# A change to a kernel

A Trainium2 kernel in raw Bass. Each change is traced through the code before it is run; then its result is given, and at the end why.

## The inputs

From the reference program:

~~~python
kernel_name = 'mk_metaformer_d1_conv_nchw384_r2_16ce35'
~~~

The reference program's inputs, by name, type and shape:

~~~text
x: float32 [16, 192, 32, 32]
L0_conv_temperature: float32 [8, 1, 1]
L0_conv_qkv_w: float32 [576, 192]
L0_conv_qkv_b: float32 [576]
L0_conv_proj_w: float32 [192, 192]
L0_conv_proj_b: float32 [192]
L0_ffn_gate_w: float32 [192, 4]
L0_ffn_gate_b: float32 [4]
L0_ffn_w1: float32 [4, 192, 768]
L0_ffn_b1: float32 [4, 768]
L0_ffn_w2: float32 [4, 768, 192]
L0_ffn_b2: float32 [4, 192]
~~~

## The kernel

This version passes the check below. Parts that the changes do not touch are left out, as marked.

~~~python
from contextlib import ExitStack
import concourse.bass as bass
from concourse import mybir
F32 = mybir.dt.float32
F16 = mybir.dt.float16
I32 = mybir.dt.int32
ALU = mybir.AluOpType
ACT = mybir.ActivationFunctionType
AX = mybir.AxisListType
B, C, NTOK = 16, 192, 1024
NH, HD = 8, 24
P = 128
HC = C // 2
NT = NTOK // P
HALF = 512
QKV = 3 * C
QCOLS = QKV // 2
WCOLS = QKV + C
WJ = WCOLS // HC
WSCALE = 64.0
OSCALE = 16.0
NE, HID = 4, 4 * C
NK = HID // P
WPIECES = 5
WUNIT = 12
EXP_RANGE = 60.0
KROWS = 4 * HD
GH = NH // 2
UNITS = NH * NT
PRING = 8
QRING = 2
LN1_EPS, LN2_EPS, NORM_EPS = 1e-6, 1e-5, 1e-12
MAGIC = 1597463007.0
PRODUCTS = [(0, 0, P), (1, 1, P), (2, 2, P), (0, 3, P), (1, 4, 64)]
class Steps:
    def __init__(self, eng, sem, base=0):
        self.eng, self.sem, self.base, self.n = eng, sem, base, 0
    def mark(self, ins):
        ins.then_inc(self.sem, 1)
        self.n += 1
        return self.n
    def wait(self, n):
        self.eng.wait_ge(self.sem, self.base + n)
    def now(self, ins):
        self.wait(self.mark(ins))
def rsqrt(eng, steps, v, y, t, part):
    if part == 0:
        rsqrt_guess(eng, steps, v, y, t)
    steps.now(eng.scalar_tensor_tensor(t, y, -0.5, y, ALU.mult, ALU.mult))
    steps.now(eng.tensor_tensor(t, t, v, ALU.mult))
    steps.now(eng.scalar_tensor_tensor(y, t, 1.5, y, ALU.add, ALU.mult))
def rsqrt_guess(eng, steps, v, y, t):
    steps.now(eng.tensor_scalar(t.bitcast(I32), v.bitcast(I32), 1, None, ALU.logical_shift_right))
    steps.now(eng.tensor_scalar(y.bitcast(I32), t.bitcast(I32), -1.0, MAGIC, ALU.mult, ALU.add))
def mean_and_var(eng, steps, stats, mean, var, t, eps, done=None):
    steps.mark(eng.tensor_tensor(mean, stats[:, :, 1], stats[:, :, 4], ALU.add))
    steps.mark(eng.tensor_tensor(t, stats[:, :, 1], stats[:, :, 4], ALU.subtract))
    steps.now(eng.tensor_tensor(var, stats[:, :, 2], stats[:, :, 5], ALU.add))
    steps.mark(eng.tensor_scalar(mean, mean, 0.5, 0.0, ALU.mult, ALU.add))
    steps.mark(eng.tensor_scalar(t, t, 0.5, 0.0, ALU.mult, ALU.add))
    steps.now(eng.tensor_scalar(var, var, 1.0 / C, eps, ALU.mult, ALU.add))
    steps.now(eng.tensor_tensor(t, t, t, ALU.mult))
    last = eng.tensor_tensor(var, var, t, ALU.add)
    if done is None:
        steps.now(last)
    else:
        last.then_inc(done, 1)
class Mlp:
    def __init__(self, nc, ctx):
        def sb(name, shape, dt=F32):
            return ctx.enter_context(nc.sbuf_tensor(name, shape, dt))
        even = sb("even", [P, 2 * NH * NTOK], F16)
        self.w1 = even[:, 0:NE * 5 * HID].rearrange("p (e s n) -> p e s n", e=NE, s=5)
        self.stacks_even = even[0:KROWS, :].rearrange("p (a h n) -> p a h n", a=2, h=NH)
        heads = sb("heads", [P, NE * 2 * NK * C], F16)
        nqk = NT * 2 * C
        self.w2 = heads[:, :].rearrange("p (e s k c) -> p e s k c", e=NE, s=2, k=NK)
        self.qk = heads[:, 0:2 * nqk].bitcast(F32).rearrange("p (t h d) -> p t h d", t=NT, h=2 * NH)
        self.qk_split = heads[:, 2 * nqk:2 * nqk + QRING * 8 * C].rearrange("p (r h a d) -> p r h a d", r=QRING, a=4, d=HD)
        tokens = sb("tokens", [P, 2 * NTOK + NT * C])
        self.stage1 = tokens[:, 0:3 * HID].rearrange("p (s n) -> p s n", s=3)
        self.stage2 = tokens[:, 3 * HID:3 * HID + NK * C].rearrange("p (k c) -> p k c", k=NK)
        self.x_in = tokens[0:HC, 0:2 * NTOK].rearrange("p (k n) -> p k n", k=2)
        self.x_tok = tokens[:, 2 * NTOK:].rearrange("p (t c) -> p t c", t=NT)
        self.stage_g = sb("stage_g", [P, 3, NE])
        self.stage_b = sb("stage_b", [NE * NK, P])
        self.bias2 = sb("bias2", [P, NE, C])
        self.bias_g = sb("bias_g", [P, NE])
        self.s_bl = ctx.enter_context(nc.semaphore("m_b_load"))
        self.s_load = ctx.enter_context(nc.semaphore("m_w_load"))
        self.s_split = ctx.enter_context(nc.semaphore("m_w_split"))
    def load_small(self, dma, gate_w, gate_b, b1, b2):
        for s, (lo, hi) in enumerate(((0, P), (P, C), (64, C))):
            dma(self.stage_g[0:hi - lo, s, :], gate_w[lo:hi, :]).then_inc(self.s_bl, 16)
        dma(self.stage_g[64:P, 1, :], gate_w[0:64, :]).then_inc(self.s_bl, 16)
        dma(self.stage_b[:, :], b1.rearrange("e (k p) -> (e k) p", p=P)).then_inc(self.s_bl, 16)
        dma(self.bias2[:, :, :], b2.rearrange("(a e) c -> a e c", a=1).to_broadcast([P, NE, C])).then_inc(self.s_bl, 16)
        dma(self.bias_g[:, :], gate_b.rearrange("(a e) -> a e", a=1).to_broadcast([P, NE])).then_inc(self.s_bl, 16)
    def load_expert(self, sp, e, w1, w2):
        for s, (lo, hi, at) in enumerate(((0, P, 0), (P, C, 0), (64, C, 0))):
            sp.dma_start(self.stage1[at:at + hi - lo, s, :], w1[e, lo:hi, :]).then_inc(self.s_load, 16)
        sp.dma_start(self.stage1[64:P, 1, :], w1[e, 0:64, :]).then_inc(self.s_load, 16)
        sp.dma_start(self.stage2[:, :, :], w2[e].rearrange("(k p) c -> p k c", p=P)).then_inc(self.s_load, 16)
    def split_piece(self, dve, e, i):
# ... lines 105 to 107 left out
        if i < 2:
            dst, src = ((w1[:, e, 0:3, :], a[:, :, :]), (w2[:, e, 0, :, :], b[:, :, :]))[i]
            dve.tensor_scalar(dst, src, WSCALE, None, ALU.mult).then_inc(self.s_split, 1)
            return
        if i == 2:
            dve.wait_ge(self.s_split, WPIECES * e + 2)
        src, hi, lo = ((a[:, 0, :], w1[:, e, 0, :], w1[:, e, 3, :]),
                       (a[0:64, 1, :], w1[0:64, e, 1, :], w1[0:64, e, 4, :]),
                       (b[:, :, :], w2[:, e, 0, :, :], w2[:, e, 1, :, :]))[i - 2]
        dve.scalar_tensor_tensor(lo, src, WSCALE, hi, ALU.mult, ALU.subtract).then_inc(self.s_split, 1)
def post_order():
    out = []
    for r in range(NT + 2):
        out += [(k, r - lag) for lag, k in enumerate("abc") if 0 <= r - lag < NT]
    return out
X_UNITS = tuple(range(NT))
ROUNDS = tuple(range(13, 63, 5))
EARLY_POST = tuple(range(6, 12))
POST_SLOTS = [(3, 4)] * (NT - 1) + [(4,), (3, 4), (0,)]
def unit_jobs():
    post = iter(post_order())
    jobs = {u: [] for u in range(UNITS)}
    for t, u in enumerate(X_UNITS):
        jobs[u].append(("x", t))
    for u in EARLY_POST:
        jobs[u].append(next(post))
    jobs[ROUNDS[0] - 1].append(("n", 0))
    for r, u in enumerate(ROUNDS):
        if r < NT:
            jobs[u].append(("u", r))
            jobs[u + 1].append(("v", r))
        if r >= 2:
            jobs[u + 1].append(("q", r - 2))
            jobs[u + 3].append(("k", r - 2))
        if r + 1 < NT:
            jobs[u + 2].append(("n", r + 1))
        for v in POST_SLOTS[r]:
            jobs[u + v].append(next(post))
    assert next(post, None) is None and jobs[ROUNDS[NT + 1] + 3][-1] == ("k", NT - 1)
    return jobs
JOBS = unit_jobs()
PRE_STEPS = 63
POST_STEPS = NT
def has_pre(img):
    return not isinstance(img, int) or img + 1 < B
def has_post(img):
    return not isinstance(img, int) or img >= 1
def jobs_at(img, u):
    return [(k, t) for k, t in JOBS.get(u, []) if (has_post(img) if k in "abc" else has_pre(img))]
def jobs_of(img):
    return [j for u in range(UNITS) for j in jobs_at(img, u)]
def on_scalar(img, kind):
    if isinstance(img, int) and img == -1:
        return kind in "qkn"
    if isinstance(img, int) and img == B:
        return kind == "b"
    return kind in "qn"
def count(img, jobs, scalar=None):
    return sum(scalar is None or on_scalar(img, k) == scalar for k, _ in jobs)
def jobs_before(img, scalar=None):
    if isinstance(img, int) and img <= 1 or isinstance(img, int) and img == B:
        return sum(count(i, jobs_of(i), scalar) for i in range(-1, img))
    return jobs_before(1, scalar) + count(2, jobs_of(2), scalar) * (img - 1)
def attention_phase(nc, ctx, mlp, mlp_args, x, temp, qkv_w, qkv_b, proj_w, proj_b, x1_tokens):
    def sb(name, shape, dt=F32):
        return ctx.enter_context(nc.sbuf_tensor(name, shape, dt))
    def sem(name):
        return ctx.enter_context(nc.semaphore(name))
    x_img = x.rearrange("b (k c) h w -> b c k (h w)", k=2)
    x1_img = x1_tokens.rearrange("(b t p) c -> b p t c", p=P, t=NT)
    ident = sb("ident", [P, P])
    ident16 = sb("ident16", [P, P], F16)
    w_all = sb("w_all", [P, 5, WCOLS], F16)
    bias_qkv = sb("bias_qkv", [P, QKV])
    bias_proj = sb("bias_proj", [P, C])
    temps = sb("temps", [P, NH])
    shift = sb("shift", [P, 2, NH])
    x_in, x_tok = mlp.x_in, mlp.x_tok
    x_res = sb("x_res", [P, 2, NT, C])
    stats = sb("stats", [P, NT, 6])
    mean = sb("mean", [P, NT])
    var = sb("var", [P, NT])
    rstd = sb("rstd", [P, NT])
    tmp8 = sb("tmp8", [P, NT])
    xn = sb("xn", [P, C])
    xn_split = sb("xn_split", [P, 2, 2 * C], F16)
    xn_t = sb("xn_t", [P, 2, 3, P], F16)
    qk, qk_split = mlp.qk, mlp.qk_split
    qk_sq = sb("qk_sq", [P, 2 * NH, HD])
    sumsq = sb("sumsq", [P, NT, 2 * NH])
    inv_norm = sb("inv_norm", [P, NT, 2 * NH])
    minus_half = sb("minus_half", [P, 2 * NH])
    v_aug = sb("v_aug", [P, 2, NT, NH, 32])
    stacks = [mlp.stacks_even, sb("stacks_odd", [KROWS, 2, NH, NTOK], F16)]
    probs = sb("probs", [P, PRING, NTOK])
    o_sb = sb("o_sb", [P, 2, 2, NTOK])
    o_norm = sb("o_norm", [P, 2, C])
    o_rec = sb("o_rec", [P, NH])
    o_split = sb("o_split", [P, 2, 2 * C], F16)
    o_t = sb("o_t", [P, 2, 3, P], F16)
    x1 = sb("x1", [P, NT, C])
    flat = probs[:, :, :].rearrange("p r n -> p (r n)")
    nsrc = WJ * 2 * C
    w_src = flat[0:HC, 0:nsrc].rearrange("p (j c) -> p j c", j=WJ)
    w_f32 = flat[:, nsrc:nsrc + 3 * WCOLS].rearrange("p (s n) -> p s n", s=3)
    ps_s = ctx.enter_context(nc.psum_tensor("ps_s", [P, 2, 2, HALF], F32))
    ps_o = ctx.enter_context(nc.psum_tensor("ps_o", [P, 2, HALF], F32))
    ps_m = ctx.enter_context(nc.psum_tensor("ps_m", [P, 2, HALF], F32))
    s_const = sem("s_const")
    s_zero = sem("s_zero")
    s_x1_free = sem("s_x1_free")
    s_wload = sem("s_wload")
    s_bload = sem("s_bload")
    s_wt = sem("s_wt")
    s_wt_free = sem("s_wt_free")
    s_setup = sem("s_setup")
    s_x = sem("s_x")
    with nc.Block() as block:
        @block.sync
        def _(sp):
            wv = qkv_w.rearrange("(j r) c -> r j c", r=HC)
            wp = proj_w.rearrange("(j r) c -> r j c", r=HC)
            for lo in (0, C):
                sp.dma_start(w_src[:, 0:6, lo:lo + C], wv).then_inc(s_wload, 16)
                sp.dma_start(w_src[:, 6:WJ, lo:lo + C], wp).then_inc(s_wload, 16)
            sp.dma_start(x_in[:, :, :], x_img[0]).then_inc(s_x, 16)
            sp.dma_start(bias_qkv[:, :], qkv_b.rearrange("(a n) -> a n", a=1).to_broadcast([P, QKV])).then_inc(s_bload, 16)
            sp.dma_start(bias_proj[:, :], proj_b.rearrange("(a n) -> a n", a=1).to_broadcast([P, C])).then_inc(s_bload, 16)
            sp.dma_start(temps[:, :], temp.rearrange("h a b -> (a b) h").to_broadcast([P, NH])).then_inc(s_bload, 16)
        @block.scalar
        def _(act):
            gate_w, gate_b, w1, b1, w2, b2 = mlp_args
            mlp.load_small(act.dma_start, gate_w, gate_b, b1, b2)
        @block.gpsimd
        def _(pool):
            pool.memset(ident[:, :], 0.0).then_inc(s_zero, 1)
            pool.memset(ident16[:, :], 0.0).then_inc(s_zero, 1)
            pool.wait_ge(s_zero, 2)
            for m in (ident, ident16):
                pool.affine_select(out=m[:, :], in_=m[:, :], compare_op=ALU.not_equal, fill=1.0, base=0,
                                   pattern=[[-1, P]], channel_multiplier=1).then_inc(s_const, 1)
            own = Steps(pool, s_const, 2)
            own.now(pool.memset(v_aug[:, :, :, :, HD:HD + 1], 1.0 / OSCALE))
            own.now(pool.memset(v_aug[:, :, :, :, HD + 1:32], 0.0))
            pool.memset(x1[:, 0, 0:1], 0.0).then_inc(s_x1_free, 16)
        @block.tensor
        def _(pe):
            pe.wait_ge(s_const, 1)
            pe.wait_ge(s_wload, 64)
            n = 0
            for s, lo in ((0, 0), (1, P), (2, 64)):
                for j in range(WJ):
                    if n >= 2:
                        pe.wait_ge(s_wt_free, n - 1)
                    pe.transpose(ps_m[:, n % 2, 0:HC], w_src[:, j, lo:lo + P], ident[0:HC, 0:HC]).then_inc(s_wt, 1)
                    n += 1
        @block.vector
        def _(dve):
            st = Steps(dve, s_setup)
            n = 0
            for s in range(3):
                for j in range(WJ):
                    dve.wait_ge(s_wt, n + 1)
                    dve.tensor_scalar(w_f32[:, s, j * HC:(j + 1) * HC], ps_m[:, n % 2, 0:HC], WSCALE, None,
                                      ALU.mult).then_inc(s_wt_free, 1)
                    n += 1
            dve.wait_ge(s_wt_free, n)
            st.now(dve.tensor_copy(w_all[:, 0:3, :], w_f32))
            st.now(dve.tensor_tensor(w_all[:, 3, :], w_f32[:, 0, :], w_all[:, 0, :], ALU.subtract))
            st.now(dve.tensor_tensor(w_all[0:64, 4, :], w_f32[0:64, 1, :], w_all[0:64, 1, :], ALU.subtract))
            dve.wait_ge(s_bload, 48)
            st.now(dve.memset(minus_half[:, :], -0.5))
            st.now(dve.tensor_scalar(shift[:, 0, :], temps[:, :], -1.0, None, ALU.mult))
            st.now(dve.tensor_tensor(shift[:, 1, :], shift[:, 0, :], temps[:, :], ALU.max))
            st.now(dve.tensor_scalar(shift[:, 0, :], shift[:, 1, :], -EXP_RANGE, 0.0, ALU.add, ALU.max))
            st.now(dve.tensor_scalar(shift[:, 1, :], shift[:, 0, :], -1.0, None, ALU.mult))
    s_job = sem("s_job")
    s_job_done = sem("s_job_done")
    s_job_act = sem("s_job_act")
    s_xn = sem("s_xn")
    s_qk = sem("s_qk")
    s_scores = sem("s_scores")
    s_probs = sem("s_probs")
    s_pv = sem("s_pv")
    s_o = sem("s_o")
    s_pre = sem("s_pre")
    s_var = sem("s_var")
    s_rstd = sem("s_rstd")
# ... lines 296 to 300 left out
    def wait_taken(eng, img, job):
        n = job if isinstance(job, int) else jobs_of(img).index(job)
        if n < 0:
            img, n = img - 1, n + len(jobs_of(img - 1))
        scalar = on_scalar(img, jobs_of(img)[n][0])
        eng.wait_ge(s_job_act if scalar else s_job_done,
                    jobs_before(img, scalar) + count(img, jobs_of(img)[:n + 1], scalar))
    def job_bank(img, n):
        if isinstance(img, int) and img == B and n % 6 >= 2:
            return ps_s[:, (n % 6 - 2) // 2, n % 2, :]
        return ps_m[:, n % 2, :]
    def sp_image(sp, img):
        if not isinstance(img, int) or img + 2 < B:
            sp.wait_ge(s_job, jobs_before(img) + jobs_of(img).index(("x", NT - 1)) + 1)
            nxt = img + 2 if isinstance(img, int) else (img + 2) % B
            sp.dma_start(x_in[:, :, :], x_img[nxt]).then_inc(s_x, 16)
        if isinstance(img, int) and img == B - 1:
            sp.wait_ge(s_job, jobs_before(B - 1))
            sp.wait_ge(s_x, 16 * (B + 1))
            sp.wait_ge(s_xn, NT * B)
            sp.wait_ge(s_res, B)
            for e in range(NE):
                if e:
                    sp.wait_ge(mlp.s_split, WPIECES * e)
                mlp.load_expert(sp, e, mlp_args[2], mlp_args[4])
        if has_post(img):
            wait_taken(sp, img, ("c", NT - 1))
            sp.dma_start(x1_img[img - 1], x1[:, :, :]).then_inc(s_x1_free, 16)
    def scores(pe, img, par, u):
        g, m, j = u // (UNITS // 2), u % (UNITS // 2) // GH, u % GH
        h = g * GH + j
        if u == 0:
            last = jobs_of(img - 1)
            for kind in "qk":
                wait_taken(pe, img, last.index((kind, NT - 1)) - len(last))
        if not (isinstance(img, int) and UNITS * img + u < 2):
            pe.wait_ge(s_probs, UNITS * img + (u - 1))
        for f in range(2):
            mm = pe.matmul(ps_s[:, u % 2, f, :], stacks[par][:, 1, h, m * P:(m + 1) * P],
                           stacks[par][:, 0, h, f * HALF:(f + 1) * HALF], start=True, stop=True)
        mm.then_inc(s_scores, 1)
    def pv(pe, img, par, k):
        p, f = k // 2, k % 2
        g, m = p // (UNITS // 4), p % (UNITS // 4) // 2
        if f == 0:
            pe.wait_ge(s_probs, UNITS * img + 2 * p + 2)
        if p % (UNITS // 4) == 0 and not (isinstance(img, int) and img == 0 and g == 0):
            pe.wait_ge(s_o, 4 * img + 2 * g + f - 1)
        for u in (2 * p, 2 * p + 1):
            j = u % GH
            mm = pe.matmul(ps_o[32 * j:32 * j + 32, f, :], v_aug[:, par, m, g * GH + j, :],
                           probs[:, u % PRING, f * HALF:(f + 1) * HALF], start=(m == 0), stop=(m == NT - 1))
        mm.then_inc(s_pv, 1)
    def products(pe, out, rows_t, cols):
        for i, (c, w, rows) in enumerate(PRODUCTS):
            mm = pe.matmul(out, rows_t[0:rows, c, :], w_all[0:rows, w, cols], start=(i == 0), stop=(i == 4))
        return mm
    def pe_job(pe, img, par, n, job):
        kind, t = job
        bank = job_bank(img, n)
        if isinstance(img, int) and img == B and n == 2:
            pe.wait_ge(s_probs, UNITS * B)
        elif isinstance(img, int) and img == B and n > 2:
            if n >= 6:
# ... lines 365 to 369 left out
        if kind == "x":
            if t == 0:
                pe.wait_ge(s_x, 16 * (img + 2))
            for k in range(2):
                mm = pe.transpose(bank[:, k * HC:(k + 1) * HC], x_in[:, k, tile], ident[0:HC, 0:HC])
        elif kind == "n":
            pe.wait_ge(s_xn, npre + t + 1)
            b16 = bank.bitcast(F16)
            for k in range(3):
                mm = pe.transpose(b16[:, k * P:(k + 1) * P], xn_split[:, t % 2, k * P:(k + 1) * P], ident16[:, :])
        elif kind in "uv":
            if kind == "u":
                wait_taken(pe, img, ("n", t))
            off = QCOLS * "uv".index(kind)
            mm = products(pe, bank[:, 0:QCOLS], xn_t[:, t % 2, :, :], slice(off, off + QCOLS))
        elif kind in "qk":
            if kind == "q":
                pe.wait_ge(s_qk, npre + t + 1)
            b16 = bank.bitcast(F16)
            for h in range(NH):
                mm = pe.transpose(b16[0:4 * HD, h * P:(h + 1) * P],
                                  qk_split[:, t % QRING, NH * "qk".index(kind) + h, :, :].rearrange("p a d -> p (a d)"),
                                  ident16[:, :])
        elif kind == "a":
            if t == 0:
                pe.wait_ge(s_o, 4 * img)
            for g in range(2):
                mm = pe.transpose(bank[:, g * P:(g + 1) * P], o_sb[:, 1 - par, g, tile], ident[:, :])
        elif kind == "b":
            pe.wait_ge(s_o_lo, NT * (img - 1) + t + 1)
            b16 = bank.bitcast(F16)
            for k in range(3):
                mm = pe.transpose(b16[:, k * P:(k + 1) * P], o_split[:, t % 2, k * P:(k + 1) * P], ident16[:, :])
# ... lines 403 to 406 left out
    def pe_image(pe, img, par, attend=True):
        n = 0
        for u in range(UNITS):
            if attend:
                scores(pe, img, par, u)
            if u >= 3 and attend:
                pv(pe, img, par, u - 3)
            elif u < 3 and has_post(img):
                pv(pe, img - 1, 1 - par, UNITS - 3 + u)
            for job in jobs_at(img, u):
                pe_job(pe, img, par, n, job)
                n += 1
    def act_image(act, img, par, attend=True):
        n = 0
        for u in range(UNITS):
            if attend:
                act.wait_ge(s_scores, UNITS * img + u + 1)
                if not (isinstance(img, int) and UNITS * img + u < PRING):
                    act.wait_ge(s_pv, UNITS * img + 2 * ((u - PRING) // 2) + 2)
                h = u // (UNITS // 2) * GH + u % GH
                act.activation(probs[:, u % PRING, :], ps_s[:, u % 2, :, :].rearrange("p f n -> p (f n)"),
                               ACT.Exp, bias=shift[:, 1, h:h + 1], scale=temps[:, h:h + 1]).then_inc(s_probs, 1)
            for kind, t in jobs_at(img, u):
                scalar, bank = on_scalar(img, kind), job_bank(img, n)
                if scalar:
                    act.wait_ge(s_job, jobs_before(img) + n + 1)
                if scalar and kind in "nb":
                    act.activation((xn_t if kind == "n" else o_t)[:, t % 2, :, :].rearrange("p k n -> p (k n)"),
                                   bank.bitcast(F16)[:, 0:3 * P], ACT.Copy).then_inc(s_job_act, 1)
                elif scalar:
                    act.activation(stacks[1 - par][:, "qk".index(kind), :, t * P:(t + 1) * P],
                                   bank.bitcast(F16)[0:KROWS, :].rearrange("p (h n) -> p h n", h=NH),
                                   ACT.Copy).then_inc(s_job_act, 1)
                n += 1
    def take_o(dve, img, par, g, f):
        dve.wait_ge(s_pv, UNITS * img + UNITS // 2 * (g + 1) - 1 + f)
        dve.tensor_copy(o_sb[:, par, g, f * HALF:(f + 1) * HALF], ps_o[:, f, :]).then_inc(s_o, 1)
    def dve_job(dve, img, par, n, job, pre, post):
        kind, t = job
        done = jobs_before(img, False) + count(img, jobs_of(img)[:n], False)
        bank = job_bank(img, n)
        dve.wait_ge(s_job, jobs_before(img) + n + 1)
        if not (isinstance(img, int) and img == -1 and n == 0):
            dve.wait_ge(s_job_done, done)
        nxt = 1 - par
        if kind == "x":
            if t == 0 and not (isinstance(img, int) and img == -1):
                dve.wait_ge(s_res, img + 1)
            dve.bn_stats(stats[:, t, :], bank[:, 0:C])
            dve.tensor_copy(x_tok[:, t, :], bank[:, 0:C]).then_inc(s_job_done, 1)
        elif kind == "u":
            dve.scalar_tensor_tensor(qk[:, t, :, :].rearrange("p h d -> p (h d)")[:, 0:QCOLS], bank[:, 0:QCOLS],
                                     1.0 / WSCALE, bias_qkv[:, 0:QCOLS], ALU.mult, ALU.add).then_inc(s_job_done, 1)
        elif kind == "v":
            dve.scalar_tensor_tensor(v_aug[:, nxt, t, :, 0:HD], bank[:, HC:HC + C].rearrange("p (h d) -> p h d", d=HD),
                                     1.0 / WSCALE, bias_qkv[:, 2 * C:QKV].rearrange("p (h d) -> p h d", d=HD),
                                     ALU.mult, ALU.add)
            dve.scalar_tensor_tensor(qk[:, t, :, :].rearrange("p h d -> p (h d)")[:, QCOLS:2 * C], bank[:, 0:HC],
                                     1.0 / WSCALE, bias_qkv[:, QCOLS:2 * C], ALU.mult, ALU.add).then_inc(s_job_done, 1)
        elif kind in "qk":
            dve.tensor_copy(stacks[nxt][:, "qk".index(kind), :, t * P:(t + 1) * P],
                            bank.bitcast(F16)[0:KROWS, :].rearrange("p (h n) -> p h n", h=NH)).then_inc(s_job_done, 1)
        elif kind == "a":
            o = bank[:, 0:2 * P].rearrange("p (h d) -> p h d", d=32)
            post.now(dve.reciprocal(o_rec[:, :], o[:, :, HD]))
            if t >= 2:
                dve.wait_ge(s_o_lo, NT * (img - 1) + t - 1)
            elif not (isinstance(img, int) and img == 1):
                dve.wait_ge(s_o_lo, NT * (img - 1))
            rec = o_rec[:, :].unsqueeze(2).to_broadcast([P, NH, HD])
            hi = o_split[:, t % 2, 0:C]
            dve.tensor_tensor(o_norm[:, t % 2, :].rearrange("p (h d) -> p h d", d=HD), o[:, :, 0:HD], rec, ALU.mult)
            dve.tensor_tensor(hi.rearrange("p (h d) -> p h d", d=HD), o[:, :, 0:HD], rec,
                              ALU.mult).then_inc(s_job_done, 1)
        elif kind == "b":
            dve.tensor_copy(o_t[:, t % 2, :, :].rearrange("p k n -> p (k n)"),
                            bank.bitcast(F16)[:, 0:3 * P]).then_inc(s_job_done, 1)
        else:
            if t == 0:
                dve.wait_ge(s_x1_free, 16 * img)
                if not has_pre(img):
                    dve.wait_ge(s_res, img)
            dve.scalar_tensor_tensor(x1[:, t, :], bank[:, 0:C], 1.0 / (WSCALE * OSCALE), x_res[:, nxt, t, :],
                                     ALU.mult, ALU.add).then_inc(s_job_done, 1)
    def split_rows(dve, img, t, pre):
        if t == 0:
            dve.wait_ge(s_rstd, img + 2)
        else:
            dve.wait_ge(s_xn, NT * (img + 1) + t)
        if t >= 2:
            wait_taken(dve, img, ("n", t - 2))
        pre.now(dve.tensor_scalar(xn[:, :], x_tok[:, t, :], mean[:, t:t + 1], rstd[:, t:t + 1],
                                  ALU.subtract, ALU.mult))
        pre.now(dve.tensor_copy(xn_split[:, t % 2, 0:C], xn[:, :]))
        dve.tensor_tensor(xn_split[:, t % 2, C:2 * C], xn[:, :], xn_split[:, t % 2, 0:C],
                          ALU.subtract).then_inc(s_xn, 1)
    def head_norms(dve, img, t, pre):
        wait_taken(dve, img, ("v", t))
        if not (isinstance(img, int) and img == -1 and t == 0):
            dve.wait_ge(s_sumsq, NT * (img + 1) + t)
        pre.now(dve.tensor_tensor(qk_sq[:, :, :], qk[:, t, :, :], qk[:, t, :, :], ALU.mult))
        dve.tensor_reduce(sumsq[:, t, :], qk_sq[:, :, :], AX.X, ALU.add).then_inc(s_sumsq, 1)
    def split_heads(dve, img, t, pre, part):
        q2, k2 = (qk[:, t, NH * i:NH * (i + 1), :].unsqueeze(2).to_broadcast([P, NH, 2, HD]) for i in range(2))
        qs, ks = (qk_split[:, t % QRING, NH * i:NH * (i + 1), :, :] for i in range(2))
        if part == 0:
            dve.wait_ge(s_inv, NT * (img + 1) + t + 1)
            pre.now(dve.scalar_tensor_tensor(qk[:, t, :, :],
                                             inv_norm[:, t, :].unsqueeze(2).to_broadcast([P, 2 * NH, HD]),
                                             1.0 / NORM_EPS, qk[:, t, :, :], ALU.min, ALU.mult))
        elif part == 1:
            if t >= QRING:
                wait_taken(dve, img, ("k", t - QRING))
            pre.mark(dve.tensor_copy(qs[:, :, 0:4:2, :], q2))
            pre.now(dve.tensor_copy(ks[:, :, 0:2, :], k2))
            pre.mark(dve.tensor_tensor(qs[:, :, 1:4:2, :], q2, qs[:, :, 0:4:2, :], ALU.subtract))
        else:
            dve.tensor_tensor(ks[:, :, 2:4, :], k2, ks[:, :, 0:2, :], ALU.subtract).then_inc(s_qk, 1)
    def pool_image(pool, img, par):
        for u in range(UNITS):
            if has_pre(img) and u == X_UNITS[-1] + 1:
                pool.wait_ge(s_var, img + 2)
                pool.tensor_tensor(rstd[:, :], var[:, :], minus_half[:, 0:NT], ALU.pow).then_inc(s_rstd, 1)
            for kind, t in jobs_at(img, u):
                if kind == "a":
                    wait_taken(pool, img, ("a", t))
                    pool.tensor_tensor(o_split[:, t % 2, C:2 * C], o_norm[:, t % 2, :], o_split[:, t % 2, 0:C],
                                       ALU.subtract).then_inc(s_o_lo, 1)
            if has_pre(img) and u - 1 in ROUNDS[:NT]:
                t = ROUNDS.index(u - 1)
                pool.wait_ge(s_sumsq, NT * (img + 1) + t + 1)
                pool.tensor_tensor(inv_norm[:, t, :], sumsq[:, t, :], minus_half[:, :], ALU.pow).then_inc(s_inv, 1)
        if not has_pre(img):
            return
# ... lines 541 to 544 left out
        pool.tensor_tensor(x_res[:, 1 - par, :, :], x_tok[:, :, :],
                           bias_proj[:, :].unsqueeze(1).to_broadcast([P, NT, C]), ALU.add).then_inc(s_res, 1)
    def dve_image(dve, img, par, attend=True):
        n = 0
        pre = Steps(dve, s_pre, PRE_STEPS * (img + 1))
        post = Steps(dve, s_post, POST_STEPS * (img - 1))
        if has_pre(img) and not (isinstance(img, int) and img == -1):
            dve.wait_ge(s_xn, NT * (img + 1))
            dve.wait_ge(s_qk, NT * (img + 1))
        for u in range(UNITS):
            if u in (1, 2) and has_post(img):
                take_o(dve, img - 1, 1 - par, 1, u - 1)
# ... lines 557 to 562 left out
            if isinstance(img, int) and img == B - 1 and WUNIT <= u and (u % WUNIT) < WPIECES and u // WUNIT <= NE:
                if u == WUNIT:
                    dve.wait_ge(s_probs, UNITS * (B - 1))
                    dve.wait_ge(s_sumsq, NT * B)
                    dve.wait_ge(s_qk, NT * B)
                    dve.wait_ge(s_job, jobs_before(B - 1))
                mlp.split_piece(dve, u // WUNIT - 1, u % WUNIT)
            if has_pre(img):
                if u == X_UNITS[-1] + 1:
# ... lines 572 to 580 left out
                if v in (0, 2, 3) and 0 < r <= NT:
                    split_heads(dve, img, r - 1, pre, (0, 2, 3).index(v))
                if v == 4 and 0 <= r and r + 2 < NT:
                    split_rows(dve, img, r + 2, pre)
        if has_post(img):
            assert post.n == POST_STEPS, post.n
        if has_pre(img):
            assert pre.n == PRE_STEPS, (pre.n, PRE_STEPS)
    with nc.Block() as block:
        @block.sync
        def _(sp):
            sp_image(sp, -1)
            sp_image(sp, 0)
            with sp.Fori(0, B // 2 - 1) as i:
                for k in range(2):
                    sp_image(sp, i * 2 + 1 + k)
            sp_image(sp, B - 1)
            sp_image(sp, B)
            sp.wait_ge(s_x1_free, 16 * (B + 1))
        @block.tensor
        def _(pe):
            pe_image(pe, -1, 1, attend=False)
            pe_image(pe, 0, 0)
            with pe.Fori(0, B // 2 - 1) as i:
                for k in range(2):
                    pe_image(pe, i * 2 + 1 + k, 1 - k)
            pe_image(pe, B - 1, 1)
            pe_image(pe, B, 0, attend=False)
        @block.scalar
        def _(act):
            act_image(act, -1, 1, attend=False)
            act_image(act, 0, 0)
            with act.Fori(0, B // 2 - 1) as i:
                for k in range(2):
                    act_image(act, i * 2 + 1 + k, 1 - k)
            act_image(act, B - 1, 1)
            act_image(act, B, 0, attend=False)
        @block.gpsimd
        def _(pool):
            pool_image(pool, -1, 1)
            pool_image(pool, 0, 0)
            with pool.Fori(0, B // 2 - 1) as i:
                for k in range(2):
                    pool_image(pool, i * 2 + 1 + k, 1 - k)
            pool_image(pool, B - 1, 1)
            pool_image(pool, B, 0)
        @block.vector
        def _(dve):
            dve_image(dve, -1, 1, attend=False)
            dve_image(dve, 0, 0)
            with dve.Fori(0, B // 2 - 1) as i:
                for k in range(2):
                    dve_image(dve, i * 2 + 1 + k, 1 - k)
            dve_image(dve, B - 1, 1)
            dve_image(dve, B, 0, attend=False)
BT = 4
BTOK = BT * P
NBLK = B * NTOK // BTOK
STEPS = NE * NK
LAG = 2
HBUF, HSPLIT = 3, 4
MLP_PRE_STEPS = 59
F_AT, N_AT, G_AT = 4, 11, 15
EXP_AT, GATE_AT = 16, 17
def mlp_jobs_at(blk, n):
    post = not isinstance(blk, int) or blk >= 1
    pre = not isinstance(blk, int) or blk + 1 < NBLK
    jobs = []
    if post and F_AT <= n < F_AT + BT:
        jobs.append(("f", n - F_AT))
    if pre and N_AT <= n < N_AT + BT:
        jobs.append(("n", n - N_AT))
    if pre and n == G_AT:
        jobs.append(("g", 0))
    return jobs
def mlp_job_base(blk):
    if isinstance(blk, int) and blk <= 0:
        return (BT + 1) * (blk + 1)
    if isinstance(blk, int) and blk == NBLK:
        return mlp_job_base(blk - 1) + BT
    return 2 * (BT + 1) + (2 * BT + 1) * (blk - 1)
def mlp_phase(nc, ctx, mlp, x1_tokens, out):
    def sb(name, shape, dt=F32):
        return ctx.enter_context(nc.sbuf_tensor(name, shape, dt))
    def sem(name):
        return ctx.enter_context(nc.semaphore(name))
    x1_blk = x1_tokens.rearrange("(q t p) c -> q p t c", p=P, t=BT)
    out_img = out.rearrange("b (k c) h w -> b c k (h w)", k=2)
    ident = sb("m_ident", [P, P])
    ident16 = sb("m_ident16", [P, P], F16)
    w1_sb, w2_sb = mlp.w1, mlp.w2
    wg_sb = sb("wg_sb", [P, 5, NE], F16)
    bias1 = sb("bias1", [P, NE * NK])
    bias2, bias_g, stage_g, stage_b = mlp.bias2, mlp.bias_g, mlp.stage_g, mlp.stage_b
    lower = sb("lower", [P, NE, NE])
    x1_in = sb("x1_in", [P, BT, C])
# ... lines 677 to 681 left out
    xn = sb("m_xn", [P, BT, C])
    xn_split = sb("m_xn_split", [P, BT, 2 * C], F16)
    xn_t = sb("m_xn_t", [P, 2, 3, BTOK], F16)
    h_f32 = sb("h_f32", [P, HBUF, BTOK])
    h_split = sb("h_split", [P, HSPLIT, 2, BTOK], F16)
    acc = sb("acc", [P, 2, BT, C])
    logits = sb("logits", [P, BT, NE])
# ... lines 689 to 698 left out
    ps_h = ctx.enter_context(nc.psum_tensor("ps_h", [P, HBUF, BTOK], F32))
    ps_y = ctx.enter_context(nc.psum_tensor("ps_y", [P, 2, 2, 512], F32))
    ps_j = ctx.enter_context(nc.psum_tensor("ps_j", [P, 512], F32))
    s_zero, s_const = sem("m_zero"), sem("m_const")
    s_bl = mlp.s_bl
    s_b1 = sem("m_b1")
    s_hi = sem("m_hi")
# ... lines 706 to 710 left out
    with nc.Block() as block:
        @block.sync
        def _(sp):
            sp.dma_start(x1_in[:, :, :], x1_blk[0]).then_inc(s_x1, 16)
        @block.scalar
        def _(act):
            act.wait_ge(s_bl, 16 * 7)
            act.activation(wg_sb[:, 0:3, :], stage_g[:, :, :], ACT.Copy, scale=WSCALE).then_inc(s_hi, 1)
        @block.gpsimd
        def _(pool):
            pool.memset(ident[:, :], 0.0).then_inc(s_zero, 1)
            pool.memset(ident16[:, :], 0.0).then_inc(s_zero, 1)
            pool.memset(lower[:, :, :], 0.0).then_inc(s_zero, 1)
            pool.wait_ge(s_zero, 3)
            for m in (ident, ident16):
                pool.affine_select(out=m[:, :], in_=m[:, :], compare_op=ALU.not_equal, fill=1.0, base=0,
                                   pattern=[[-1, P]], channel_multiplier=1).then_inc(s_const, 1)
            own = Steps(pool, s_const, 2)
            for i in range(1, NE):
                own.now(pool.memset(lower[:, i, 0:i], 1.0))
            pool.memset(y_out[:, 0, 0:1], 0.0).then_inc(s_out, 16)
        @block.tensor
        def _(pe):
            pe.wait_ge(s_const, 1)
            pe.wait_ge(s_bl, 16 * 7)
            pe.transpose(ps_j[:, 0:NE * NK], stage_b[:, :], ident[0:NE * NK, 0:NE * NK]).then_inc(s_b1, 1)
        @block.vector
        def _(dve):
            st = Steps(dve, s_setup)
            dve.wait_ge(s_hi, 1)
            for a, hi, lo in gate_parts:
                st.mark(dve.scalar_tensor_tensor(lo, a, WSCALE, hi, ALU.mult, ALU.subtract))
            dve.wait_ge(s_b1, 1)
            dve.tensor_copy(bias1[:, :], ps_j[:, 0:NE * NK])
# ... lines 745 to 757 left out
    def first(blk):
        return isinstance(blk, int) and blk == -1
    def sp_block(sp, blk, img, half):
        if not isinstance(blk, int) or blk >= 1:
            sp.wait_ge(s_job_done, mlp_job_base(blk) + BT)
            sp.dma_start(out_img[img][:, :, half * BTOK:(half + 1) * BTOK], y_out[:, :, :]).then_inc(s_out, 16)
        if not isinstance(blk, int) or blk + 2 < NBLK:
            nxt = blk + 2 if isinstance(blk, int) else (blk + 2) % NBLK
            sp.wait_ge(s_acc0, blk + 2)
            sp.dma_start(x1_in[:, :, :], x1_blk[nxt]).then_inc(s_x1, 16)
    def first_product(pe, blk, par, n):
        e, k = n // NK, n % NK
        if n == 0:
            pe.wait_ge(s_job_done, mlp_job_base(blk))
        if not (isinstance(blk, int) and STEPS * blk + n < HBUF):
            pe.wait_ge(s_gelu, STEPS * blk + n - HBUF + 1)
        for i, (c, w, rows) in enumerate(PRODUCTS):
            mm = pe.matmul(ps_h[:, n % HBUF, :], w1_sb[0:rows, e, w, k * P:(k + 1) * P], xn_t[0:rows, par, c, :],
                           start=(i == 0), stop=(i == 4))
        mm.then_inc(s_w1, 1)
# ... lines 778 to 791 left out
        kind, t = job
# ... lines 793 to 811 left out
    def pe_block(pe, blk, par, main=True):
        base, j = mlp_job_base(blk), 0
        for n in range(STEPS):
            if main:
                first_product(pe, blk, par, n)
            if n >= LAG and main:
                second_product(pe, blk, n - LAG)
            elif n < LAG and (not isinstance(blk, int) or blk >= 1):
                second_product(pe, blk - 1, STEPS - LAG + n)
            for job in mlp_jobs_at(blk, n):
                pe_mlp_job(pe, blk, par, base, j, job)
                j += 1
    def act_block(act, blk, main=True):
        for n in range(STEPS):
            if main:
# ... lines 827 to 833 left out
                act.activation(h_f32[:, n % HBUF, :], ps_h[:, n % HBUF, :], ACT.Gelu, bias=bias1[:, n:n + 1],
                               scale=1.0 / WSCALE).then_inc(s_gelu, 1)
            if n == EXP_AT and (not isinstance(blk, int) or blk + 1 < NBLK):
                act.wait_ge(s_logit, blk + 2)
                act.activation(expo[:, :, :], logits[:, :, :], ACT.Exp).then_inc(s_exp, 1)
    def pool_block(pool, blk):
        for n in range(STEPS):
            pool.wait_ge(s_gelu, STEPS * blk + n + 1)
            if not (isinstance(blk, int) and STEPS * blk + n < HSPLIT):
                pool.wait_ge(s_w2, STEPS * blk + n - HSPLIT + 1)
            pool.tensor_tensor(h_split[:, n % HSPLIT, 1, :], h_f32[:, n % HBUF, :], h_split[:, n % HSPLIT, 0, :],
                               ALU.subtract).then_inc(s_h, 1)
    def add_expert(dve, blk, par, e, own):
        dve.wait_ge(s_w2, STEPS * blk + (e + 1) * NK)
        for t in range(BT):
            ins = dve.scalar_tensor_tensor(acc[:, par, t, :], ps_y[:, e % 2, t // 2, (t % 2) * C:(t % 2 + 1) * C],
                                           gates_w[:, par, t, e:e + 1], acc[:, par, t, :], ALU.mult, ALU.add)
            if t < BT - 1:
                own.mark(ins)
        ins.then_inc(s_acc, 1)
        dve.wait_ge(s_acc, NE * blk + e + 1)
    def mlp_dve_job(dve, blk, par, base, j, job, pre):
        kind, t = job
# ... lines 857 to 864 left out
        elif kind == "n":
            dve.tensor_copy(xn_t[:, 1 - par, :, t * P:(t + 1) * P],
                            ps_j[:, :].bitcast(F16)[:, 0:3 * P].rearrange("p (k n) -> p k n", k=3)).then_inc(s_job_done, 1)
        else:
            dve.scalar_tensor_tensor(logits[:, :, :], ps_j[:, 0:BT * NE].rearrange("p (t e) -> p t e", e=NE),
                                     1.0 / WSCALE, bias_g[:, :].unsqueeze(1).to_broadcast([P, BT, NE]),
                                     ALU.mult, ALU.add).then_inc(s_job_done, 1)
            dve.wait_ge(s_job_done, base + j + 1)
            pre.now(dve.tensor_reduce(top[:, :], logits[:, :, :], AX.X, ALU.max))
            dve.tensor_tensor(logits[:, :, :], logits[:, :, :], top[:, :].unsqueeze(2).to_broadcast([P, BT, NE]),
                              ALU.subtract).then_inc(s_logit, 1)
    def gate_weights(dve, blk, nxt, pre):
        dve.wait_ge(s_exp, blk + 2)
        dve.wait_ge(s_logit, blk + 2)
# ... lines 879 to 896 left out
        pre.now(dve.tensor_scalar(gates_w[:, nxt, :, :], gates[:, nxt, :, :], 1.0 / WSCALE, None, ALU.mult))
    def start_acc(dve, blk, nxt, t, pre):
        src = x1_in[:, t, :]
        for e in range(NE):
            ins = dve.scalar_tensor_tensor(acc[:, nxt, t, :], bias2[:, e, :], gates[:, nxt, t, e:e + 1], src,
                                           ALU.mult, ALU.add)
            src = acc[:, nxt, t, :]
            if t < BT - 1 or e < NE - 1:
                pre.now(ins)
        if t == BT - 1:
            ins.then_inc(s_acc0, 1)
            dve.wait_ge(s_acc0, blk + 2)
    def dve_block(dve, blk, par, main=True):
# ... lines 910 to 912 left out
        nxt = 1 - par
        pre = Steps(dve, s_pre, MLP_PRE_STEPS * (blk + 1))
# ... lines 915 to 917 left out
        for n in range(STEPS):
# ... lines 919 to 922 left out
            if has_pre:
# ... lines 924 to 941 left out
                if n == 10:
                    dve.tensor_tensor(xn_split[:, :, C:2 * C], xn[:, :, :], xn_split[:, :, 0:C],
                                      ALU.subtract).then_inc(s_xn, 1)
            for job in mlp_jobs_at(blk, n):
                mlp_dve_job(dve, blk, par, base, j, job, pre)
# ... lines 947 to 956 left out
        def _(sp):
            sp_block(sp, -1, 0, 0)
            sp_block(sp, 0, 0, 0)
            with sp.Fori(0, NBLK // 2 - 1) as i:
                for k in range(2):
                    sp_block(sp, i * 2 + 1 + k, i, k)
            sp_block(sp, NBLK - 1, B - 1, 0)
            sp_block(sp, NBLK, B - 1, 1)
            sp.wait_ge(s_out, 16 * (NBLK + 1))
        @block.tensor
        def _(pe):
            pe_block(pe, -1, 1, main=False)
            pe_block(pe, 0, 0)
            with pe.Fori(0, NBLK // 2 - 1) as i:
                for k in range(2):
                    pe_block(pe, i * 2 + 1 + k, 1 - k)
            pe_block(pe, NBLK - 1, 1)
            pe_block(pe, NBLK, 0, main=False)
        @block.scalar
        def _(act):
            act_block(act, -1, main=False)
            act_block(act, 0)
            with act.Fori(0, NBLK // 2 - 1) as i:
                for k in range(2):
                    act_block(act, i * 2 + 1 + k)
            act_block(act, NBLK - 1)
        @block.gpsimd
        def _(pool):
            pool_block(pool, 0)
            with pool.Fori(0, NBLK // 2 - 1) as i:
                for k in range(2):
                    pool_block(pool, i * 2 + 1 + k)
            pool_block(pool, NBLK - 1)
        @block.vector
        def _(dve):
            dve_block(dve, -1, 1, main=False)
            dve_block(dve, 0, 0)
            with dve.Fori(0, NBLK // 2 - 1) as i:
                for k in range(2):
                    dve_block(dve, i * 2 + 1 + k, 1 - k)
            dve_block(dve, NBLK - 1, 1)
            dve_block(dve, NBLK, 0, main=False)
_INS = ['x', 'L0_conv_temperature', 'L0_conv_qkv_w', 'L0_conv_qkv_b', 'L0_conv_proj_w', 'L0_conv_proj_b',
        'L0_ffn_gate_w', 'L0_ffn_gate_b', 'L0_ffn_w1', 'L0_ffn_b1', 'L0_ffn_w2', 'L0_ffn_b2']
_OUTS = [((B, C, 32, 32), 'float32')]
def metaformer_block(nc, x, temp, qkv_w, qkv_b, proj_w, proj_b, gate_w, gate_b, w1, b1, w2, b2, out, x1_tokens=None):
    if x1_tokens is None:
        x1_tokens = nc.dram_tensor("x1_tokens", [B * NTOK, C], F32, kind="Internal").ap()
    mlp_args = (gate_w, gate_b, w1, b1, w2, b2)
    with ExitStack() as both:
        mlp = Mlp(nc, both)
        with ExitStack() as ctx:
            attention_phase(nc, ctx, mlp, mlp_args, x, temp, qkv_w, qkv_b, proj_w, proj_b, x1_tokens)
        with ExitStack() as ctx:
            mlp_phase(nc, ctx, mlp, x1_tokens, out)
def kernel(**inputs):
# ... lines 1013 to 1017 left out
    for name in _INS:
        a = _np.ascontiguousarray(inputs[name])
        arrays[f"in_{name}_dram"] = a
        args.append(nc.dram_tensor(f"in_{name}_dram", a.shape, mybir.dt.from_np(a.dtype), kind="ExternalInput").ap())
    for i, (shape, dtype) in enumerate(_OUTS):
        dt = mybir.dt.from_np(_np.dtype(dtype))
        args.append(nc.dram_tensor(f"out_{i}_dram", shape, dt, kind="ExternalOutput").ap())
# ... lines 1025 to 1028 left out
~~~

## The check

Each version is built for the chip and then run in the instruction-level simulator with its race detector on. The run must end, and the outputs must be finite and agree with the reference within bounds. A version can fail by a data race, a semaphore race, a deadlock, NaN or inf, wrong values, a read of memory that it has not written, or a refusal by the build. The simulator fills memory that was never written with NaN and refuses most reads of bytes that still belong to an earlier tile.

## Change 1, to the kernel above

~~~diff
--- before.py
+++ after.py
@@ -25,6 +25,7 @@
 WUNIT = 12
 EXP_RANGE = 60.0
 KROWS = 4 * HD
+SROWS = KROWS + 2
 GH = NH // 2
 UNITS = NH * NT
 PRING = 8
@@ -71,7 +72,7 @@
             return ctx.enter_context(nc.sbuf_tensor(name, shape, dt))
         even = sb("even", [P, 2 * NH * NTOK], F16)
         self.w1 = even[:, 0:NE * 5 * HID].rearrange("p (e s n) -> p e s n", e=NE, s=5)
-        self.stacks_even = even[0:KROWS, :].rearrange("p (a h n) -> p a h n", a=2, h=NH)
+        self.stacks_even = even[0:SROWS, :].rearrange("p (a h n) -> p a h n", a=2, h=NH)
         heads = sb("heads", [P, NE * 2 * NK * C], F16)
         nqk = NT * 2 * C
         self.w2 = heads[:, :].rearrange("p (e s k c) -> p e s k c", e=NE, s=2, k=NK)
@@ -146,7 +147,7 @@
     assert next(post, None) is None and jobs[ROUNDS[NT + 1] + 3][-1] == ("k", NT - 1)
     return jobs
 JOBS = unit_jobs()
-PRE_STEPS = 63
+PRE_STEPS = 63 + NT
 POST_STEPS = NT
 def has_pre(img):
     return not isinstance(img, int) or img + 1 < B
@@ -182,6 +183,9 @@
     bias_proj = sb("bias_proj", [P, C])
     temps = sb("temps", [P, NH])
     shift = sb("shift", [P, 2, NH])
+    shift_hi = sb("shift_hi", [P, NH], F16)
+    temps16 = sb("temps16", [P, 2 * NH])
+    scale16 = sb("scale16", [P, 2 * NH])
     x_in, x_tok = mlp.x_in, mlp.x_tok
     x_res = sb("x_res", [P, 2, NT, C])
     stats = sb("stats", [P, NT, 6])
@@ -198,7 +202,7 @@
     inv_norm = sb("inv_norm", [P, NT, 2 * NH])
     minus_half = sb("minus_half", [P, 2 * NH])
     v_aug = sb("v_aug", [P, 2, NT, NH, 32])
-    stacks = [mlp.stacks_even, sb("stacks_odd", [KROWS, 2, NH, NTOK], F16)]
+    stacks = [mlp.stacks_even, sb("stacks_odd", [SROWS, 2, NH, NTOK], F16)]
     probs = sb("probs", [P, PRING, NTOK])
     o_sb = sb("o_sb", [P, 2, 2, NTOK])
     o_norm = sb("o_norm", [P, 2, C])
@@ -221,6 +225,8 @@
     s_wt = sem("s_wt")
     s_wt_free = sem("s_wt_free")
     s_setup = sem("s_setup")
+    s_shift = sem("s_shift")
+    s_ones = sem("s_ones")
     s_x = sem("s_x")
     with nc.Block() as block:
         @block.sync
@@ -238,6 +244,11 @@
         def _(act):
             gate_w, gate_b, w1, b1, w2, b2 = mlp_args
             mlp.load_small(act.dma_start, gate_w, gate_b, b1, b2)
+            act.wait_ge(s_shift, 1)
+            for stack in stacks:
+                act.activation(stack[KROWS:SROWS, 1, :, :],
+                               shift[KROWS:SROWS, 1, :].unsqueeze(2).to_broadcast([SROWS - KROWS, NH, NTOK]),
+                               ACT.Copy).then_inc(s_ones, 1)
         @block.gpsimd
         def _(pool):
             pool.memset(ident[:, :], 0.0).then_inc(s_zero, 1)
@@ -264,6 +275,22 @@
         @block.vector
         def _(dve):
             st = Steps(dve, s_setup)
+            for stack in stacks:
+                dve.memset(stack[KROWS:SROWS, 0, :, :], 1.0).then_inc(s_ones, 1)
+            dve.wait_ge(s_bload, 48)
+            st.mark(dve.memset(minus_half[:, :], -0.5))
+            st.mark(dve.memset(temps16[:, 0:NH], 1.0))
+            st.mark(dve.tensor_copy(temps16[:, NH:2 * NH], temps[:, :]))
+            st.now(dve.tensor_scalar(shift[:, 0, :], temps[:, :], -1.0, None, ALU.mult))
+            st.now(dve.tensor_tensor(shift[:, 1, :], shift[:, 0, :], temps[:, :], ALU.max))
+            st.now(dve.tensor_scalar(shift[:, 0, :], shift[:, 1, :], -EXP_RANGE, 0.0, ALU.add, ALU.max))
+            st.now(dve.tensor_scalar(shift[:, 1, :], shift[:, 0, :], -1.0, None, ALU.mult))
+            st.now(dve.tensor_copy(shift_hi[:, :], shift[:, 1, :]))
+            st.now(dve.tensor_tensor(shift[:, 1, :], shift[:, 1, :], shift_hi[:, :], ALU.subtract))
+            st.now(dve.tensor_tensor(shift[:, 0, :], shift_hi[:, :], shift[:, 1, :], ALU.subtract))
+            dve.wait_ge(s_const, 1)
+            dve.scalar_tensor_tensor(shift[:, 1, :], shift[:, 0, :], ident[:, KROWS:KROWS + 1], shift[:, 1, :],
+                                     ALU.mult, ALU.add).then_inc(s_shift, 1)
             n = 0
             for s in range(3):
                 for j in range(WJ):
@@ -275,12 +302,6 @@
             st.now(dve.tensor_copy(w_all[:, 0:3, :], w_f32))
             st.now(dve.tensor_tensor(w_all[:, 3, :], w_f32[:, 0, :], w_all[:, 0, :], ALU.subtract))
             st.now(dve.tensor_tensor(w_all[0:64, 4, :], w_f32[0:64, 1, :], w_all[0:64, 1, :], ALU.subtract))
-            dve.wait_ge(s_bload, 48)
-            st.now(dve.memset(minus_half[:, :], -0.5))
-            st.now(dve.tensor_scalar(shift[:, 0, :], temps[:, :], -1.0, None, ALU.mult))
-            st.now(dve.tensor_tensor(shift[:, 1, :], shift[:, 0, :], temps[:, :], ALU.max))
-            st.now(dve.tensor_scalar(shift[:, 0, :], shift[:, 1, :], -EXP_RANGE, 0.0, ALU.add, ALU.max))
-            st.now(dve.tensor_scalar(shift[:, 1, :], shift[:, 0, :], -1.0, None, ALU.mult))
     s_job = sem("s_job")
     s_job_done = sem("s_job_done")
     s_job_act = sem("s_job_act")
@@ -330,6 +351,7 @@
         g, m, j = u // (UNITS // 2), u % (UNITS // 2) // GH, u % GH
         h = g * GH + j
         if u == 0:
+            pe.wait_ge(s_ones, 4)
             last = jobs_of(img - 1)
             for kind in "qk":
                 wait_taken(pe, img, last.index((kind, NT - 1)) - len(last))
@@ -423,9 +445,8 @@
                 act.wait_ge(s_scores, UNITS * img + u + 1)
                 if not (isinstance(img, int) and UNITS * img + u < PRING):
                     act.wait_ge(s_pv, UNITS * img + 2 * ((u - PRING) // 2) + 2)
-                h = u // (UNITS // 2) * GH + u % GH
                 act.activation(probs[:, u % PRING, :], ps_s[:, u % 2, :, :].rearrange("p f n -> p (f n)"),
-                               ACT.Exp, bias=shift[:, 1, h:h + 1], scale=temps[:, h:h + 1]).then_inc(s_probs, 1)
+                               ACT.Exp).then_inc(s_probs, 1)
             for kind, t in jobs_at(img, u):
                 scalar, bank = on_scalar(img, kind), job_bank(img, n)
                 if scalar:
@@ -434,7 +455,7 @@
                     act.activation((xn_t if kind == "n" else o_t)[:, t % 2, :, :].rearrange("p k n -> p (k n)"),
                                    bank.bitcast(F16)[:, 0:3 * P], ACT.Copy).then_inc(s_job_act, 1)
                 elif scalar:
-                    act.activation(stacks[1 - par][:, "qk".index(kind), :, t * P:(t + 1) * P],
+                    act.activation(stacks[1 - par][0:KROWS, "qk".index(kind), :, t * P:(t + 1) * P],
                                    bank.bitcast(F16)[0:KROWS, :].rearrange("p (h n) -> p h n", h=NH),
                                    ACT.Copy).then_inc(s_job_act, 1)
                 n += 1
@@ -464,7 +485,7 @@
             dve.scalar_tensor_tensor(qk[:, t, :, :].rearrange("p h d -> p (h d)")[:, QCOLS:2 * C], bank[:, 0:HC],
                                      1.0 / WSCALE, bias_qkv[:, QCOLS:2 * C], ALU.mult, ALU.add).then_inc(s_job_done, 1)
         elif kind in "qk":
-            dve.tensor_copy(stacks[nxt][:, "qk".index(kind), :, t * P:(t + 1) * P],
+            dve.tensor_copy(stacks[nxt][0:KROWS, "qk".index(kind), :, t * P:(t + 1) * P],
                             bank.bitcast(F16)[0:KROWS, :].rearrange("p (h n) -> p h n", h=NH)).then_inc(s_job_done, 1)
         elif kind == "a":
             o = bank[:, 0:2 * P].rearrange("p (h d) -> p h d", d=32)
@@ -511,9 +532,10 @@
         qs, ks = (qk_split[:, t % QRING, NH * i:NH * (i + 1), :, :] for i in range(2))
         if part == 0:
             dve.wait_ge(s_inv, NT * (img + 1) + t + 1)
-            pre.now(dve.scalar_tensor_tensor(qk[:, t, :, :],
-                                             inv_norm[:, t, :].unsqueeze(2).to_broadcast([P, 2 * NH, HD]),
-                                             1.0 / NORM_EPS, qk[:, t, :, :], ALU.min, ALU.mult))
+            pre.now(dve.scalar_tensor_tensor(scale16[:, :], inv_norm[:, t, :], 1.0 / NORM_EPS, temps16[:, :],
+                                             ALU.min, ALU.mult))
+            pre.now(dve.tensor_tensor(qk[:, t, :, :], scale16[:, :].unsqueeze(2).to_broadcast([P, 2 * NH, HD]),
+                                      qk[:, t, :, :], ALU.mult))
         elif part == 1:
             if t >= QRING:
                 wait_taken(dve, img, ("k", t - QRING))
~~~

### Trace

1. Hunks in order.
 - `SROWS = KROWS + 2` = 98. `stacks_even` becomes `even[0:98]`.
 - `PRE_STEPS = 63 + NT` = 71.
 - New buffers: `shift_hi` [P,8] F16, `temps16` and `scale16` [P,16] F32. `stacks_odd` becomes [98,2,8,1024].
 - New semaphores: `s_shift`, `s_ones`.
 - ACT setup: waits `s_shift` 1, then fills `stack[96:98, 1]` of both stacks from `shift[96:98, 1, :]`.
 - DVE setup: fills `stack[96:98, 0]` with 1.0. The shift chain moves to the front, is extended by a high/low split, and ends on `s_shift`.
 - PE `scores`: waits `s_ones` 4 at u == 0, and the contraction now covers 98 rows.
 - ACT exp loses bias and scale. The stack copies on ACT and DVE are sliced to `0:KROWS`.
 - `split_heads` part 0 becomes two instructions through `scale16`.

2. Space. Mlp buffers: 32768 + 18432 + 14336 + 48 + 512 + 3072 + 16 = 69184 bytes per partition. Attention before: ident to shift 11616, x_res 12288, stats to tmp8 320, xn, xn_split, xn_t and qk_sq 5376, sumsq, inv_norm and minus_half 1088, v_aug 16384, stacks_odd 32768, probs 32768, o_sb 16384, o_norm to o_t 4640, x1 6144, in all 139776. Together 208960. The new buffers add 16 + 64 + 64 = 144, giving 209104. The Trainium skill's SBUF page gives about 208 KiB usable, which is 212992. The two extra rows of `stacks_odd` add no bytes per partition. There is room for about 3,700 bytes, minus any padding.

3. Setup order on DVE. Two memsets each increment `s_ones`. After `s_bload` 48, `minus_half`, `temps16[:, 0:8]` and `temps16[:, 8:16]` are marked 1, 2, 3, and the first `now` waits for 4, so all three have completed. `temps` is covered by 48 = three DMAs of 16. Then shift0 = -t; shift1 = max(-t, t); shift0 = max(|t| - 60, 0); shift1 = -shift0. `shift_hi` = fp16(shift1); shift1 becomes shift1 - hi, the low part; shift0 becomes hi - lo. Each is a `now`, so each result has landed before its reader or overwriter starts.

4. Does the last instruction give the right rows? `shift[:, 0, :] * ident[:, 96:97] + shift[:, 1, :]`: on partition 96 the scalar is 1, giving (hi - lo) + lo = hi up to fp32 rounding. On partition 97 it is 0, giving lo. Column 96 of `ident` is written by the Pool memset, then by the first `affine_select`, which makes `s_const` 1. Pool is the only engine incrementing `s_const`, and that `affine_select` is its first increment, so `dve.wait_ge(s_const, 1)` covers the read. The pointer scalar is [P,1] fp32, and every operand starts at partition 0.

5. Can the setup block deadlock? ACT issues the small loads, then waits for `s_shift`. DVE reaches that increment after `s_bload` (SP DMAs issued with no wait) and `s_const` (Pool, waiting only on its own `s_zero`). PE meanwhile runs at most two transposes ahead and waits on `s_wt_free`, which DVE reaches later. There is no cycle.

6. ACT's fill: output [2, 8, 1024] F16 at partition 96; input `shift[96:98, 1, :]`, [2, 8], broadcast to the same shape. `ACT.Copy` from SBUF to SBUF, 8192 elements, under the 64K free limit. The start partition is on a quadrant boundary. The fill is after `s_shift`, and nothing writes `shift` afterwards: the old chain was removed from the tail of the DVE setup. The waits that left with that tail were `s_bload` 48 and the `now` steps. The bload wait now stands earlier on the same engine, so `bias_qkv` is still covered for later readers on DVE.

7. `s_ones`: increments are two from DVE memsets and two from ACT fills, four in total and nowhere else. `pe.wait_ge(s_ones, 4)` needs every one of them, so no other combination can satisfy it. It is never cleared, so the repeat in each image, including inside the `Fori`, passes at once.

8. Who writes every byte of the 98 rows before PE reads? For image 0, par 0, stack even: rows 0 to 95 by the q and k jobs of image -1, awaited through `wait_taken`; row pair 96:98 in a = 0 by memset and in a = 1 by ACT. For image 1, par 1, stack odd: the same, both stacks being in the loops. In the steady images only `0:KROWS` is rewritten, on ACT for q and DVE for k, so the two rows persist. Without the slice the 98-row destination would disagree with the 96-row source; both copies carry the slice.

9. Is `even` overwritten as `w1` while its rows 96 and 97 are still read? The expert splits start in image 15 at u = 12, after `dve.wait_ge(s_probs, UNITS * (B - 1))`. That count means exp of all units of images 0 to 14, hence their score matmuls, has completed. Image 15 has par 1 and reads the odd stack. The ACT fill precedes through `s_ones`, PE, `s_scores`, ACT and `s_probs`. Closed by that wait.

10. Arithmetic of the score. Old: exp(temp · (q·k) + shift). `scores` uses a = 1 (k) as stationary and a = 0 (q) as moving. `temps16` is 1 for the first 8 heads (q) and temp for the last 8 (k), matching `qk[:, t, NH*i ...]` with i = 0 for q. Rows 96 and 97 contribute hi·1 + lo·1 = shift of head h, as the stack index is h in both places. Head h of a unit is g·GH + j in `scores`, the same head ACT computed before. fp16 hi and lo hold about 22 bits, and the sum is in fp32 PSUM. The k values are scaled in fp32 before splitting, so relative accuracy is that of before.

11. Does `inv_norm` see scaled k? `head_norms` squares `qk` at the v slot of the round, and part 0 runs later, after `s_inv`. The norms are taken from unscaled values. The minimum with 1/NORM_EPS is still applied before multiplication.

12. Hazards of `scale16`: written by a `now`, read by the next `now`. The next token tile overwrites it only after that second wait. Pool's later rewrite of `inv_norm` follows DVE's later `s_sumsq` increments, which come after these completed steps. `qk[:, t]` in place uses one pass with out = in1 exactly, no shifted overlap. `temps16` is fully written at setup, as in step 3.

13. Step count. Part 0 is called for r - 1 = 0 to 7, eight times per image, each now counting 2: 63 + 8 = 71 = `PRE_STEPS`. Bases are multiples of 71 per image, so `s_pre` waits line up in the first, loop and last pre images. Lines 572 to 580 of `dve_image` are left out, but the diff does not touch them.

14. Exp without bias or scale reads PSUM [P,1024] as before. The MLP's `expo` activation uses the same argument form. `temps` and `shift` lose their in-loop readers and nothing rewrites them. `h` has no other use in `act_image`.

15. Weighing. No fault was found. The riskiest new access is PE's read of rows 96:98 in both stacks, written by two engines in the setup block; `pe.wait_ge(s_ones, 4)` closes it, and the step count closes at 71. The forecast is that the version passes, with residual doubt over unseen lines and builder checks.

Verdict before the run: it passes the check (chance of passing: 88 in 100).

### Result

The version passed the check. It also gave the right result on a Trainium2 chip.

## Why change 1 passed

A near version failed with a data race:

~~~text
RaceCondition: Serialization hazard (Pool instruction with Q7 core 0 writing SBUF partitions 96-111 then Pool instruction with Q7 core 6 writing SBUF partitions 96-111): the earlier instruction is Pool instruction #13 and engine Pool is only synchronized with Pool instructions through #11 when the current instruction issues; two Q7 cores both reading, or both writing, the same 16 SBUF partitions at the same time can corrupt data and hang the Pool engine (seen on trn2 hardware). Make the Pool engine wait for the earlier instruction's completion before it issues the current one.
Earlier instruction:
[cut]
~~~

From that version to this one:

~~~diff
--- before.py
+++ after.py
@@ -261,6 +261,4 @@
             own.now(pool.memset(v_aug[:, :, :, :, HD:HD + 1], 1.0 / OSCALE))
             own.now(pool.memset(v_aug[:, :, :, :, HD + 1:32], 0.0))
-            for stack in stacks:
-                pool.memset(stack[KROWS:SROWS, 0, :, :], 1.0).then_inc(s_ones, 1)
             pool.memset(x1[:, 0, 0:1], 0.0).then_inc(s_x1_free, 16)
         @block.tensor
@@ -278,4 +276,6 @@
         def _(dve):
             st = Steps(dve, s_setup)
+            for stack in stacks:
+                dve.memset(stack[KROWS:SROWS, 0, :, :], 1.0).then_inc(s_ones, 1)
             dve.wait_ge(s_bload, 48)
             st.mark(dve.memset(minus_half[:, :], -0.5))
~~~

The place most easily broken is which engine writes the ones into rows 96:98. In the near version Pool did it: `pool.memset(stack[KROWS:SROWS, 0, :, :], 1.0).then_inc(s_ones, 1)`, twice, then `pool.memset(x1[:, 0, 0:1], 0.0)` with no Pool wait between.

Counted from the operand's start partition 96, core 0 writes 96-111. The `x1` memset starts at partition 0, so core 6 writes 96-111. The cut message names no lines; likely #13 is the second stack memset, #11 the last `own.now` memset, and the later instruction the `x1` memset. `s_ones` counts the stack memsets, but Pool never waits on it. The bytes differ; the shared 16 partitions are the hazard.

Here `dve.memset(stack[KROWS:SROWS, 0, :, :], 1.0).then_inc(s_ones, 1)` runs on VectorE, so no Pool memset in that block starts at 96. The `x1` memset follows `own.now(...)`, which waits. The total stays four, two from DVE and two from ACT, and `pe.wait_ge(s_ones, 4)` still needs all.

The deciding rule is the message's; the Trainium skill's GPSIMD page adds that consecutive Pool instructions are no barrier between cores. The passing version was right on the chip. The near version on a chip: not run.

The trace in hindsight. Steps 7 and 8 traced four `s_ones` increments, and a writer for each of the 98 rows of both stacks before PE reads. Recounted: 209104 bytes, about 3,700 left, 63 + 8 = 71 steps, s_probs 960 before the expert splits.

The trace weighed the memset's count and rows but not its engine: it never asked what the same fill would do on Pool beside the `x1` memset. Step 11 places `head_norms` at the v slot, and its calls stand in left-out lines of `dve_image`; step 13 also leans on those lines. The pass settles the step count and the doubt over builder checks left in step 15.

To carry over. When a small fill at a nonzero start partition is placed on Pool, check the neighbouring Pool instructions: cores are counted from the operand's start, so two unwaited instructions with different starts can put two cores on the same 16 partitions.
